# A change to a kernel

A Trainium2 kernel in raw Bass. Each change is traced through the code before it is run; then its result is given, and at the end why.

## The inputs

The reference program's inputs, by name, type and shape:

~~~text
x: float32 [8, 512, 256]
cond_1024: float32 [8, 256]
L0_cond_router_W: float32 [512, 8]
L0_cond_router_bias: float32 [8]
L0_cond_w1: float32 [256, 512]
L0_cond_w3: float32 [256, 512]
L0_cond_w2: float32 [512, 256]
L0_cond_W1e: float32 [8, 256, 256]
L0_cond_W2e: float32 [8, 256, 256]
L1_cond_Wxz: float32 [256, 256]
L1_cond_bxz: float32 [256]
L1_cond_Whz: float32 [256, 256]
L1_cond_bhz: float32 [256]
L1_cond_Wxr: float32 [256, 256]
L1_cond_bxr: float32 [256]
L1_cond_Whr: float32 [256, 256]
L1_cond_bhr: float32 [256]
L1_cond_Wxh: float32 [256, 256]
L1_cond_bxh: float32 [256]
L1_cond_Whh: float32 [256, 256]
L1_cond_bhh: float32 [256]
L1_cond_Whq: float32 [256, 256]
L1_cond_bhq: float32 [256]
~~~

## The kernel

This version passes the check below. Parts that the changes do not touch are left out, as marked.

~~~python
import concourse.bass as bass
from concourse import mybir
from contextlib import ExitStack
def moe_then_gru(nc, x, cond, router_w, router_b, w1, w3, w2, we1, we2,
                 wxz, bxz, whz, bhz, wxr, bxr, whr, bhr, wxh, bxh, whh, bhh, whq, bhq, out):
    F32 = mybir.dt.float32
    F32R = mybir.dt.float32r
    ALU = mybir.AluOpType
    ACT = mybir.ActivationFunctionType
    AX = mybir.AxisListType
    B, T, C = x.shape
    P = 128
    TS = P // B
    NT = T // TS
    KC = C // P
    HS = w1.shape[1]
    NE = we1.shape[0]
    HE = we1.shape[2]
    NSH = HS // P
    NUP = NSH + NE
    NDN = 1 + NE
    HRING = NE // 2
    NG = 4
    GW = C // NG
    Q = 32
    NI = GW // Q
    GATES = 3
    RW = GATES * GW
    TOP_K = 2
    SHARE = 1.0 / (1 + TOP_K)
    HALF = TS // 2
    ctx = ExitStack()
    with ctx:
        def sb(name, shape, dtype=F32):
            return ctx.enter_context(nc.sbuf_tensor(name, shape, dtype))
        def sem(name):
            return ctx.enter_context(nc.semaphore(name))
        x_all = sb("x_all", [P, NT, C])
        xT_all = sb("xT_all", [P, NT, KC, P])
        cond_tok = sb("cond_tok", [P, C])
        condT = sb("condT", [P, KC, P])
# ... lines 42 to 48 left out
        gru_raw = sb("gru_raw", [P, 11, KC, C])
        raw = [gru_raw[:, r, :, :] for r in range(7)]
        ordered = {r: gru_raw[:, 7 + i, :, :] for i, r in enumerate((1, 3, 5, 6))}
        we2_raw = gru_raw[:, 0:NE, :, :]
        we2_high = sb("we2_high", [P, NE, HE // P, C], F32R)
        we2_low = sb("we2_low", [P, NE, HE // P, C], F32R)
        wxT = sb("wxT", [P, KC, NG, GATES, GW])
        whT = sb("whT", [P, GATES, NI, C])
        wqT = sb("wqT", [P, NI, C])
        bias_x = sb("bias_x", [P, NG, GATES, GW])
        bias_h = sb("bias_h", [P, NG, GATES, GW])
        bias_q = sb("bias_q", [P, C])
        ident = sb("ident", [P, P])
# ... lines 62 to 85 left out
        x1T = sb("x1T", [P, KC, P])
        spent = gru_raw[:, :, :, :].rearrange("p r o c -> p (r o c)")
        xs = spent[:, 0:TS * RW].rearrange("p (t c) -> p t c", t=TS)
        spent = spent[:, TS * RW:]
        xproj = spent[:, 0:NG * RW].rearrange("p (j c) -> p j c", j=NG)
        spent = spent[:, NG * RW:]
        x_res, y_bias, y_out = (spent[:, i * C:(i + 1) * C] for i in range(3))
        yst = spent[:, 3 * C:3 * C + NI * P].rearrange("p (i t) -> p i t", i=NI)
        h0_rows = sb("h0_rows", [P, NI, Q])
        t_r = sb("t_r", [P, NI, Q])
        t_z = sb("t_z", [P, NI, Q])
        t_h = sb("t_h", [P, NI, Q])
        t_rT = sb("t_rT", [P, NI, Q])
        t_zT = sb("t_zT", [P, NI, Q])
        rhT = sb("rhT", [P, NI, B])
        h0T = sb("h0T", [P, NI, Q])
        factors = sb("factors", [P, NI, B, 2])
        terms = sb("terms", [P, NI, Q, 2])
        hist = sb("hist", [P, TS, NI, B, 2])
        bank = [ctx.enter_context(nc.psum_tensor(f"bank{i}", [P, 512], F32)) for i in range(8)]
        r_ps, zc_ps = bank[0], bank[1]
        up_ps = bank[2:5]
        dn_ps = bank[5:7]
        misc = bank[7]
        tr_ps = bank[0:4]
        lg_ps = bank[4:6]
        by_token = nc.dram_tensor("gate_inputs_by_token", [P, NG, RW], F32, kind="Internal").ap()
        ld_x = [sem(f"ld_x{h}") for h in range(2)]
        ld_router = sem("ld_router")
        ld_gru = sem("ld_gru")
        ld_bias = sem("ld_bias")
        ld_w13 = sem("ld_w13")
        ld_w2 = sem("ld_w2")
        ld_we1 = sem("ld_we1")
        ld_we2 = [sem(f"ld_we2_{part}") for part in range(3)]
        ident0 = sem("ident0")
        ident_ready = sem("ident_ready")
        consts_ready = sem("consts_ready")
        ordered_done = sem("ordered_done")
        tr_done = sem("tr_done")
        tr_act = sem("tr_act")
        tr_dve = sem("tr_dve")
        rw_zeroed = sem("rw_zeroed")
        rw_ready = sem("rw_ready")
        lg_done = sem("lg_done")
        lgT_ready = sem("lgT_ready")
        logits_done = sem("logits_done")
        logits_ready = sem("logits_ready")
        score_ready = sem("score_ready")
        gates_ready = sem("gates_ready")
        dve_setup = sem("dve_setup")
        bias_ready = sem("bias_ready")
        xT_loaded = sem("xT_loaded")
        xg_loaded = sem("xg_loaded")
        up_done = sem("up_done")
        sig_done = sem("sig_done")
        silu_done = sem("silu_done")
        shared_ready = sem("shared_ready")
        gelu_ready = sem("gelu_ready")
        dn_done = sem("dn_done")
        acc_done = sem("acc_done")
# ... lines 147 to 154 left out
        bits_set = sem("bits_set")
        we2_high_ready = sem("we2_high_ready")
        we2_split = sem("we2_split")
        xs_zeroed = sem("xs_zeroed")
        low_ready = sem("low_ready")
        seeded_r = sem("seeded_r")
        seeded_zc = sem("seeded_zc")
        hT_ready = sem("hT_ready")
        r_done = sem("r_done")
        z_done = sem("z_done")
        c_done = sem("c_done")
        tr_ready = sem("tr_ready")
        tz_ready = sem("tz_ready")
        th_ready = sem("th_ready")
        trT_done = sem("trT_done")
        tzT_done = sem("tzT_done")
        a_ready = sem("a_ready")
        thT_done = sem("thT_done")
        rhT_ready = sem("rhT_ready")
        yst_ready = sem("yst_ready")
        y_done = sem("y_done")
        kept_busy = sem("kept_busy")
        x_res_loaded = sem("x_res_loaded")
        y_bias_done = sem("y_bias_done")
        y_ready = sem("y_ready")
        out_stored = sem("out_stored")
        XG = NT * KC // 4
        TG = NT // (2 * NG)
        WORDER = [(0, "x", 0), (2, "x", 1), (4, "x", 2), (1, "h", 0), (3, "h", 1), (5, "h", 2), (6, "q", 0)]
        WSCALE = {"x": [1.0, 1.0, 1.0], "h": [1.0, 1.0, 0.5], "q": [1.0]}
        WGROUPS = [(r, kind, gate, k) for r, kind, gate in WORDER for k in range(KC)]
        NTR = XG + 1 + len(WGROUPS)
        LG_AFTER = XG + GATES * KC
        gru_w = [wxr, whr, wxz, whz, wxh, whh, whq]
        gate_bx = [bxr, bxz, bxh]
        gate_bh = [bhr, bhz, bhh]
        LDX, LDR, LDG = 16 * B, 16 * (2 + B), 16 * (7 + NG)
        LDB = 16 * (2 * GATES * 1 + 1)
        def evacuate(m):
            src = tr_ps[m % 4]
            if m < XG:
                n = 4 // KC
                return xT_all[:, m * n:(m + 1) * n, :, :].rearrange("p n k t -> p (n k t)"), src[:, 0:512], 1.0
            if m == XG:
                return condT[:, :, :].rearrange("p k t -> p (k t)"), src[:, 0:C], 1.0
            _, kind, gate, k = WGROUPS[m - XG - 1]
            s = WSCALE[kind][gate]
            if kind == "x":
                return wxT[:, k, :, gate, :], src[:, 0:C].rearrange("p (j n) -> p j n", j=NG), s
            if kind == "h":
                return whT[:, gate, k, :], src[:, 0:C], s
            return wqT[:, k, :], src[:, 0:C], s
        lgT = [a[:, :, :].rearrange("p u t -> p (u t)") for a in (hid, hid_full)]
        XP_STEP = 2
        Y_STEP = XP_STEP + KC * GATES
        OUT_STEP = 12
        UNITS = [~0, 0, ~1, 1, ~2, 2, ~3, 3] + list(range(NSH, NE))
        UP_MM = 2 * KC
        UP_COUNT1 = [1, 1, 0, 0, 0, 0, 0, 0, 0, 0, 0, 0, 0, 0, 1, 0]
        UP_COUNT2 = [4, 4, 4, 4, 3, 2, 2, 2, 2, 2, 2, 4, 4, 4, 2, 0]
        SHARED = NE
        GROUPS = [0, 1, 2, SHARED] + list(range(3, NE))
        HB = HE // P
        PARTS = [(k, part) for k in range(HB) for part in ("high high", "high low")] + [(k, "low high") for k in range(HB)]
        DN_MM = [(g, k, part) for g, e in enumerate(GROUPS)
                 for k, part in ([(k, "whole") for k in range(NSH)] if e == SHARED else PARTS)]
        DN_COUNT1 = [0, 0, 0, 0, 0, 0, 0, 0, 0, 0, 1, 1, 5, 5, 2, 4]
        DN_COUNT2 = [0, 0, 0, 0, 2, 4, 4, 4, 4, 1, 1, 0, 0, 0, 4, 8]
        def plan(counts1, counts2):
            gap1, gap2, placed = [], [], 0
            for count1, count2 in zip(counts1, counts2):
                gap1.append(range(placed, placed + count1))
                gap2.append(range(placed + count1, placed + count1 + count2))
                placed += count1 + count2
            return gap1, gap2, placed
        UP_GAP1, UP_GAP2, placed = plan(UP_COUNT1, UP_COUNT2)
        assert placed == NUP * UP_MM
        DN_GAP1, DN_GAP2, placed = plan(DN_COUNT1, DN_COUNT2)
        DN_REST = range(placed, len(DN_MM))
        ACT_GAP1 = {2: [1], 4: [3], 7: [5], 11: [7], 12: [8], 13: [9], 14: [10]}
        ACT_GAP2 = {0: [0], 2: [2], 4: [4], 8: [6], 14: [11]}
        SILU_GAP1 = {1: [(0, 0)], 3: [(1, 0)], 5: [(2, 0)], 9: [(3, 0)]}
        SILU_GAP2 = {1: [(0, 1)], 3: [(1, 1)], 5: [(2, 1)], 9: [(3, 1)]}
        LOW_GAP1 = {15: 7}
        LOW_GAP2 = {2: 0, 4: 1, 7: 2, 11: 3, 12: 4, 13: 5, 14: 6}
        ADD_GAP2 = {6: 0, 8: 1, 10: 2, 11: 3, 13: 4, 14: 5, 15: 6}
        WE2_PARTS = [slice(0, 3), slice(3, 7), slice(7, NE)]
        EARLY = 4
        SPLIT_STEP = 3
        def stages(n):
            return 0 <= n < NT, n + 2 < NT, 0 <= n + 1 < NT, 0 <= n - 1 < NT
        def iterations(eng, body):
            for n in (-2, -1, 0, 1):
                body(n, *stages(n), n + 3 < NT)
            with eng.Fori(2, NT - 3) as i:
                body(i, True, True, True, True, True)
            for n in range(NT - 3, NT + 1):
                body(n, *stages(n), n + 3 < NT)
        def dn_bank(g):
            return misc if g == NDN - 1 else dn_ps[g % 2]
        def above(n, least):
            return n >= least if isinstance(n, int) else True
        block = ctx.enter_context(nc.Block())
        @block.sync
        def _(sp):
            for h in range(2):
                for b in range(B):
                    sp.dma_start(x_all[b * TS:(b + 1) * TS, h * NT // 2:(h + 1) * NT // 2, :],
                                 x[b, h * T // 2:(h + 1) * T // 2, :].rearrange("(n t) c -> t n c", t=TS)).then_inc(ld_x[h], 16)
            sp.dma_start(rw_sb[:, :, :], router_w.rearrange("(k p) e -> p k e", p=P)).then_inc(ld_router, 16)
            sp.dma_start(rbias[:, :], router_b.rearrange("(a e) -> a e", a=1).to_broadcast([P, NE])).then_inc(ld_router, 16)
            for b in range(B):
                sp.dma_start(cond_tok[b * TS:(b + 1) * TS, :],
                             cond[b:b + 1, :].to_broadcast([TS, C])).then_inc(ld_router, 16)
            for r in range(7):
                sp.dma_start(raw[r][:, :, :], gru_w[r].rearrange("(o p) c -> p o c", p=P)).then_inc(ld_gru, 16)
            sp.wait_ge(consts_ready, 1)
            for j in range(NG):
                sp.dma_start(h0_rows[Q * j:Q * j + B, :, :], cond[:, GW * j:GW * (j + 1)].rearrange("b (i q) -> b i q", i=NI)).then_inc(ld_gru, 16)
            sp.wait_ge(tr_act, 1)
            sp.dma_start(xT_cur[:, :, :], xT_all[:, 0, :, :]).then_inc(xT_loaded, 16)
            sp.dma_start(w1_sb[:, :, :], w1.rearrange("(k p) h -> p k h", p=P)).then_inc(ld_w13, 16)
            sp.dma_start(w3_sb[:, :, :], w3.rearrange("(k p) h -> p k h", p=P)).then_inc(ld_w13, 16)
            sp.dma_start(we1_sb[:, :, :, :], we1.rearrange("e (k p) h -> p e k h", p=P)).then_inc(ld_we1, 16)
            sp.wait_ge(ordered_done, len(ordered) * KC)
            sp.wait_ge(tr_done, LG_AFTER + 1)
            for part, experts in enumerate(WE2_PARTS):
                if experts.stop > len(raw):
                    sp.wait_ge(tr_done, NTR)
                sp.dma_start(we2_raw[:, experts, :, :], we2[experts].rearrange("e (k p) c -> p e k c", p=P)).then_inc(ld_we2[part], 16)
            for gate in range(GATES):
                for dst, src in ((bias_x, gate_bx[gate]), (bias_h, gate_bh[gate])):
                    sp.dma_start(dst[:, :, gate, :], src.rearrange("(a j n) -> a j n", a=1, j=NG)
                                 .to_broadcast([P, NG, GW])).then_inc(ld_bias, 16)
            sp.dma_start(bias_q[:, :], bhq.rearrange("(a c) -> a c", a=1).to_broadcast([P, C])).then_inc(ld_bias, 16)
            sp.dma_start(w2_sb[:, :, :], w2.rearrange("(k p) c -> p k c", p=P)).then_inc(ld_w2, 16)
            def gate_rows(half, done):
                for j in range(NG):
                    src = by_token[:, j, :].rearrange("(b t) c -> b t c", b=B)[:, half * HALF:(half + 1) * HALF, :]
                    sp.dma_start(xs[Q * j:Q * j + B, half * HALF:(half + 1) * HALF, :], src).then_inc(done, 16)
            def body(n, scan, moe, proj, outs, more):
                if moe:
                    if above(n, -1):
                        sp.wait_ge(acc_done, NDN * (n + 2))
                    sp.dma_start(x_cur[:, :], x_all[:, bass.ds(n + 2, 1), :].rearrange("p a c -> p (a c)")).then_inc(xg_loaded, 16)
                    sp.wait_ge(gates_ready, 2 if above(n, EARLY - 2) else 1)
                    sp.dma_start(gates_cur[:, :], gates_all[:, bass.ds(n + 2, 1), :].rearrange("p a c -> p (a c)")).then_inc(xg_loaded, 16)
                if proj:
                    sp.wait_ge(acc_done, NDN * (n + 2))
                    sp.dma_start(x_all[:, bass.ds(n + 1, 1), :].rearrange("p a c -> p (a c)"), x1_cur[:, :]).then_inc(x1_stored, 16)
                if outs:
                    if above(n, 2):
                        sp.wait_ge(y_ready, n - 1)
                    if not proj:
                        sp.wait_ge(x1_stored, 16 * n)
                    sp.dma_start(x_res[:, :], x_all[:, bass.ds(n - 1, 1), :].rearrange("p a c -> p (a c)")).then_inc(x_res_loaded, 16)
                if proj:
                    sp.wait_ge(xp_ready, GATES * (n + 2))
                    sp.dma_start(by_token, xproj[:, :, :]).then_inc(xp_stored, 16)
                    sp.wait_ge(xp_stored, 16 * (n + 2))
# ... lines 315 to 320 left out
                if more:
                    sp.wait_ge(up_done, NUP * (n + 3))
                    sp.dma_start(xT_cur[:, :, :], xT_all[:, bass.ds(n + 3, 1), :, :].rearrange("p a k t -> p (a k) t")).then_inc(xT_loaded, 16)
                if proj:
                    if scan:
                        sp.wait_ge(seeded_zc, TS * (n + 1))
                    gate_rows(1, xs_second)
            def out_tile(n):
                return out[:, bass.ds(n * TS, TS), :]
            iterations(sp, body)
            sp.wait_ge(out_stored, 16 * NT)
        @block.gpsimd
        def _(pool):
            pool.memset(h0_rows[:, :, :], 0.0).then_inc(ident0, 1)
            pool.memset(ident[:, :], 0.0).then_inc(ident0, 1)
            pool.wait_ge(ident0, 2)
            pool.affine_select(out=ident[:, :], in_=ident[:, :], compare_op=ALU.not_equal, fill=1.0, base=0,
                               pattern=[[-1, P]], channel_multiplier=1).then_inc(ident_ready, 1)
            for e in range(NE):
                pool.memset(rank[:, e:e + 1], float(NE - e)).then_inc(ident0, 1)
            pool.memset(zeros[:, :], 0.0).then_inc(ident0, 1)
            pool.memset(factors[:, :, :, :], 0.0).then_inc(ident0, 1)
            pool.wait_ge(ident0, 2 + NE + 2)
            pool.drain().then_inc(consts_ready, 1)
            pool.wait_ge(ld_gru, LDG)
            for r, w in ordered.items():
                for o in range(KC):
                    pool.tensor_copy(w[:, o, :].rearrange("p (i j c) -> p i j c", i=NI, j=NG),
                                     raw[r][:, o, :].rearrange("p (j i c) -> p i j c", j=NG, i=NI)).then_inc(ordered_done, 1)
            pool.wait_ge(we2_split, NE)
            pool.memset(xs, 0.0).then_inc(xs_zeroed, 1)
        @block.scalar
        def _(act):
            for m in range(0, NTR, 2):
                act.wait_ge(tr_done, m + 1)
                dst, src, s = evacuate(m)
                act.activation(dst, src, ACT.Copy, scale=s).then_inc(tr_act, 1)
                if m == XG:
                    act.wait_ge(lg_done, 1)
                    act.activation(lgT[0], lg_ps[0][:, :], ACT.Copy).then_inc(lgT_ready, 1)
                if m == LG_AFTER:
                    act.wait_ge(logits_ready, 1)
                    act.activation(score[:, :, :], logits[:, :, :], ACT.Sigmoid).then_inc(score_ready, 1)
            def consume_up(n, place):
                u, ps = UNITS[place], up_ps[place % len(up_ps)]
                act.wait_ge(up_done, NUP * (n + 2) + place + 1)
                if u < 0:
                    act.activation(sig[:, ~u, :], ps[:, 0:P], ACT.Tanh, scale=0.5).then_inc(sig_done, 1)
                else:
                    if u >= 2 or above(n, -1):
                        act.wait_ge(low_ready, NE * (n + 2) + u - 1)
                    act.activation(hid_full[:, u % 2, :], ps[:, 0:2 * P], ACT.Gelu)
                    act.activation(hid_high[:, u % HRING, :], ps[:, 0:2 * P], ACT.Gelu).then_inc(gelu_ready, 1)
            def seed(n, s, ps, cols, used, done):
                if isinstance(n, int) and n == 0 and s == 0:
                    act.wait_ge(bits_set, 2)
                else:
                    act.wait_ge(used, NI * (TS * n + s))
                act.activation(ps[:, 0:cols.stop - cols.start], xs[:, s, cols], ACT.Copy).then_inc(done, 1)
            def seed_r(n, s):
                seed(n, s, r_ps, slice(0, GW), tr_ready, seeded_r)
            def seed_zc(n, s):
                seed(n, s, zc_ps, slice(GW, RW), th_ready, seeded_zc)
            def body(n, scan, moe, proj, outs, more):
                for s in range(TS):
                    after = (n, s + 1) if s + 1 < TS and scan else (n + 1, 0) if s + 1 == TS and proj else None
                    if scan:
                        act.wait_ge(r_done, TS * n + s + 1)
                        for i in range(NI):
                            act.activation(t_r[:, i, :], r_ps[:, i * Q:(i + 1) * Q], ACT.Tanh, scale=0.5).then_inc(tr_ready, 1)
                    if scan:
                        act.wait_ge(z_done, TS * n + s + 1)
                        act.activation(t_z[:, :, :].rearrange("p i q -> p (i q)"), zc_ps[:, 0:GW], ACT.Tanh, scale=0.5).then_inc(tz_ready, 1)
                    if after:
                        seed_r(*after)
# ... lines 396 to 404 left out
                    if scan:
                        act.wait_ge(c_done, TS * n + s + 1)
                        for i in range(NI):
                            act.activation(t_h[:, i, :], zc_ps[:, GW + i * Q:GW + (i + 1) * Q], ACT.Tanh, scale=-1.0).then_inc(th_ready, 1)
                    if scan and s == HALF - 2:
                        act.wait_ge(xs_second, 16 * NG * (n + 1))
                    if proj and s == TS - 2:
                        act.wait_ge(xs_first, 16 * NG * (n + 2))
                    if after:
                        seed_zc(*after)
                    if moe:
                        for u in ACT_GAP2.get(s, []):
                            consume_up(n, u)
                    if isinstance(n, int) and n == -2 and 0 <= s - SPLIT_STEP < NE:
                        e = s - SPLIT_STEP
                        for part, experts in enumerate(WE2_PARTS):
                            if e == experts.start:
                                act.wait_ge(ld_we2[part], 16)
                        act.activation(we2_high[:, e, :, :], we2_raw[:, e, :, :], ACT.Copy).then_inc(we2_high_ready, 1)
                    if proj and s == XP_STEP - 1:
                        act.wait_ge(x1T_done, n + 2)
                        act.activation(x1T[:, :, :].rearrange("p k t -> p (k t)"), misc[:, 0:C], ACT.Copy)\
                           .then_inc(x1T_ready, 1)
            iterations(act, body)
        @block.vector
        def _(dve):
            chain = [0]
            def link(ins):
                chain[0] += 1
                ins.then_inc(dve_setup, 1)
                dve.wait_ge(dve_setup, chain[0])
            dve.memset(rw_wide[:, :, :], 0.0).then_inc(rw_zeroed, 1)
            def over_tiles(a, tiles):
                return a.rearrange("p (a e) -> p a e", a=1).to_broadcast([P, tiles.stop - tiles.start, NE])
            def over_experts(a):
                return a.rearrange("p (n a) -> p n a", a=1).to_broadcast([P, a.shape[-1], NE])
            for m in range(1, NTR, 2):
                dve.wait_ge(tr_done, m + 1)
                dst, src, s = evacuate(m)
                dve.tensor_scalar(dst, src, s, None, ALU.mult).then_inc(tr_dve, 1)
                if m == XG - 1:
                    dve.wait_ge(ld_router, LDR)
                    dve.wait_ge(rw_zeroed, 1)
                    for k in range(KC):
                        dve.tensor_copy(rw_wide[:, k, 0:NE], rw_sb[:, k, :]).then_inc(rw_ready, 1)
                    dve.wait_ge(lg_done, 2)
                    dve.tensor_copy(lgT[1], lg_ps[1][:, :]).then_inc(lgT_ready, 1)
                if m == LG_AFTER - 1:
                    dve.wait_ge(logits_done, 1)
                    link(dve.tensor_copy(rbase[:, :], misc[:, NT * NE:(NT + 1) * NE]))
                    dve.tensor_tensor(logits[:, :, :], misc[:, 0:NT * NE].rearrange("p (n e) -> p n e", e=NE),
                                      over_tiles(rbase[:, :], slice(0, NT)), ALU.add).then_inc(logits_ready, 1)
            dve.wait_ge(ld_gru, LDG)
            link(dve.transpose(h0T[:, :, :].rearrange("p i q -> p (i q)"), h0_rows[:, :, :].rearrange("p i q -> p (i q)")))
            for i in range(NI):
                dve.tensor_copy(hist[:, TS - 1, i, :, 1], h0T[:, i, 0:B]).then_inc(hT_ready, 1)
            def score_tiles(tiles):
                dve.wait_ge(consts_ready, 1)
                dve.wait_ge(score_ready, 1)
                link(dve.tensor_tensor(sel[:, tiles, :], score[:, tiles, :], over_tiles(rbias[:, :], tiles), ALU.add))
            def find_best(tiles):
                link(dve.tensor_reduce(best[:, tiles], sel[:, tiles, :], AX.X, ALU.max))
                link(dve.tensor_tensor(hit[:, tiles, :], sel[:, tiles, :], over_experts(best[:, tiles]), ALU.is_equal))
                link(dve.tensor_tensor(hit[:, tiles, :], hit[:, tiles, :], over_tiles(rank[:, :], tiles), ALU.mult))
            def choose(k, tiles):
                link(dve.tensor_reduce(best[:, tiles], hit[:, tiles, :], AX.X, ALU.max))
                link(dve.tensor_tensor(first[:, tiles, :], hit[:, tiles, :], over_experts(best[:, tiles]), ALU.is_equal))
                if k == 0:
                    link(dve.tensor_copy(mask[:, tiles, :], first[:, tiles, :]))
                    link(dve.scalar_tensor_tensor(sel[:, tiles, :], first[:, tiles, :], -1e30, sel[:, tiles, :], ALU.mult, ALU.add))
                else:
                    link(dve.tensor_tensor(mask[:, tiles, :], mask[:, tiles, :], first[:, tiles, :], ALU.add))
            def sum_chosen(tiles):
                link(dve.tensor_tensor(score[:, tiles, :], score[:, tiles, :], mask[:, tiles, :], ALU.mult))
                link(dve.tensor_reduce(den[:, tiles], score[:, tiles, :], AX.X, ALU.add))
                link(dve.tensor_scalar(okay[:, tiles], den[:, tiles], 1e-9, None, ALU.is_gt))
                link(dve.tensor_scalar(rden[:, tiles], den[:, tiles], 1e-9, None, ALU.add))
                link(dve.reciprocal(rden[:, tiles], rden[:, tiles]))
                link(dve.scalar_tensor_tensor(rden[:, tiles], rden[:, tiles], SHARE, okay[:, tiles], ALU.mult, ALU.mult))
                link(dve.tensor_scalar(okay[:, tiles], okay[:, tiles], -SHARE / TOP_K, SHARE / TOP_K, ALU.mult, ALU.add))
            def make_gates(tiles):
                link(dve.tensor_tensor(score[:, tiles, :], score[:, tiles, :], over_experts(rden[:, tiles]), ALU.mult))
                link(dve.tensor_tensor(mask[:, tiles, :], mask[:, tiles, :], over_experts(okay[:, tiles]), ALU.mult))
                dve.tensor_tensor(gates_all[:, tiles, :], score[:, tiles, :], mask[:, tiles, :], ALU.add).then_inc(gates_ready, 1)
# ... lines 489 to 495 left out
            def gate_biases():
                dve.wait_ge(ld_bias, LDB)
                dve.tensor_tensor(bias_x[:, :, :, :], bias_x[:, :, :, :], bias_h[:, :, :, :], ALU.add).then_inc(bias_ready, 1)
            late = slice(EARLY, NT)
            SETUP = {(-2, 15): gate_biases, (-1, 0): lambda: score_tiles(late),
# ... lines 501 to 503 left out
            def shared_hidden(n, u, second, scan):
                ps = up_ps[UNITS.index(~u) % len(up_ps)]
                if not second:
                    dve.wait_ge(sig_done, NSH * (n + 2) + u + 1)
                    dve.scalar_tensor_tensor(sig[:, u, :], sig[:, u, :], 1.0, ps[:, 0:P], ALU.add, ALU.mult)\
                       .then_inc(silu_done, 1)
                else:
                    if not scan:
                        dve.wait_ge(silu_done, NSH * (n + 2) + u + 1)
                    dve.tensor_tensor(hid[:, u, :], sig[:, u, :], ps[:, P:2 * P], ALU.mult).then_inc(shared_ready, 1)
            def split_low(n, e):
                dve.wait_ge(gelu_ready, NE * (n + 2) + e + 1)
                dve.tensor_tensor(hid_low[:, e % HRING, :], hid_full[:, e % 2, :],
                                  hid_high[:, e % HRING, :].bitcast(F32), ALU.subtract).then_inc(low_ready, 1)
# ... lines 518 to 530 left out
            def add_bias(n, q):
                dve.wait_ge(xp_done, GATES * (n + 1) + q + 1)
                if isinstance(n, int) and n == -1:
                    dve.wait_ge(bias_ready, 1)
                else:
                    dve.wait_ge(xp_stored, 16 * (n + 1))
                    dve.wait_ge(xs_second, 16 * NG * (n + 1))
                    if q == GATES - 1:
                        dve.wait_ge(seeded_zc, TS * n + HALF)
                cols = slice(q * C, (q + 1) * C)
# ... lines 541 to 544 left out
            def finish_out(n):
                dve.wait_ge(y_done, n)
                if above(n, 2):
                    dve.wait_ge(y_ready, n - 1)
                dve.tensor_tensor(y_bias[:, :], misc[:, 0:C], bias_q[:, :], ALU.add).then_inc(y_bias_done, 1)
            def add_x1(n):
                dve.wait_ge(y_bias_done, n)
                dve.wait_ge(x_res_loaded, 16 * n)
                if above(n, 2):
                    dve.wait_ge(out_stored, 16 * (n - 1))
                dve.tensor_tensor(y_out[:, :], y_bias[:, :], x_res[:, :], ALU.add).then_inc(y_ready, 1)
# ... lines 556 to 593 left out
                    if proj and s >= XP_STEP and (s - XP_STEP) % 2 == 1 and s < Y_STEP:
                        add_bias(n, (s - XP_STEP) // 2)
                    if moe:
                        for u, second in SILU_GAP2.get(s, []):
                            shared_hidden(n, u, second, scan)
                    if outs and s == Y_STEP + NI - 1:
                        finish_out(n)
                    if outs and s == OUT_STEP:
                        add_x1(n)
                    if moe and s in LOW_GAP2:
                        split_low(n, LOW_GAP2[s])
                    if moe and s in ADD_GAP2:
                        accumulate(n, ADD_GAP2[s], scan)
                    if isinstance(n, int) and (n, s) in SETUP:
                        SETUP[n, s]()
                    if isinstance(n, int) and n == -2:
                        e = s - SPLIT_STEP
                        if 0 <= e < NE:
                            dve.wait_ge(we2_high_ready, e + 1)
                            dve.tensor_tensor(we2_low[:, e, :, :], we2_raw[:, e, :, :], we2_high[:, e, :, :].bitcast(F32), ALU.subtract)\
                               .then_inc(we2_split, 1)
            iterations(dve, body)
        @block.tensor
        def _(pe):
            pe.wait_ge(ident_ready, 1)
            pe.wait_ge(consts_ready, 1)
            def transposes(m):
                if m >= 4:
                    pe.wait_ge(tr_act if m % 2 == 0 else tr_dve, (m - 4) // 2 + 1)
                dst = tr_ps[m % 4]
                if m < XG:
                    blocks = [x_all[:, (4 * m + i) // KC, ((4 * m + i) % KC) * P:((4 * m + i) % KC + 1) * P] for i in range(4)]
                elif m == XG:
                    blocks = [cond_tok[:, k * P:(k + 1) * P] for k in range(KC)]
                else:
                    r, kind, gate, k = WGROUPS[m - XG - 1]
                    blocks = [(raw[r] if kind == "x" else ordered[r])[:, o, k * P:(k + 1) * P] for o in range(KC)]
                for i, blk in enumerate(blocks):
                    last = pe.transpose(dst[:, i * P:(i + 1) * P], blk, ident[:, :])
                last.then_inc(tr_done, 1)
            for h in range(2):
                pe.wait_ge(ld_x[h], LDX)
                for m in range(h * XG // 2, (h + 1) * XG // 2):
                    transposes(m)
            pe.wait_ge(ld_router, LDR)
            transposes(XG)
            pe.wait_ge(rw_ready, KC)
            pe.wait_ge(tr_act, XG // 2 + 1)
            pe.wait_ge(tr_dve, XG // 2)
            for h in range(2):
                for k in range(KC):
                    for j in range(NG):
                        first_tile = (h * NG + j) * TG
                        last = pe.matmul(lg_ps[h][Q * j:Q * (j + 1), :], rw_wide[:, k, :],
                                         xT_all[:, first_tile:first_tile + TG, k, :],
                                         start=(k == 0), stop=(k == KC - 1), tile_position=(0, Q * j), skip_group_check=True)
                last.then_inc(lg_done, 1)
            pe.wait_ge(ld_gru, LDG)
            for m in range(XG + 1, LG_AFTER + 1):
                transposes(m)
            for k in range(KC):
                pe.matmul(misc[:, NT * NE:(NT + 1) * NE], condT[:, k, :], rw_sb[:, KC + k, :], start=(k == 0), stop=(k == KC - 1))
            for h in range(2):
                pe.wait_ge(lgT_ready, h + 1)
                for i in range(TG):
                    last = pe.matmul(misc[:, 0:NT * NE].rearrange("p (h j i e) -> p h i j e", h=2, j=NG, i=TG)[:, h, i, :, :],
                                     lgT[h][:, i * P:(i + 1) * P],
                                     ident[:, :].rearrange("p (j q) -> p j q", j=NG)[:, :, 0:NE], start=True, stop=True)
            last.then_inc(logits_done, 1)
            pe.wait_ge(ordered_done, len(ordered) * KC)
            for m in range(LG_AFTER + 1, NTR):
                transposes(m)
            pe.wait_ge(tr_act, (NTR + 1) // 2)
            pe.wait_ge(tr_dve, NTR // 2)
            for p in (r_ps, zc_ps):
                pe.matmul(p[:, 0:2 * GW], zeros[:, :], zeros[:, 0:2 * GW], start=True, stop=True).then_inc(bits_set, 1)
            def up(n, m):
                place, half, k = m // UP_MM, m % UP_MM // KC, m % KC
                u, ring = UNITS[place], len(up_ps)
                if m % UP_MM == 0:
                    if place == 0:
                        pe.wait_ge(xT_loaded, 16 * (n + 3))
                        if isinstance(n, int) and n == -2:
                            pe.wait_ge(ld_w13, 32)
                            pe.wait_ge(ld_we1, 16)
                    if place >= ring:
                        before = UNITS[place - ring]
                        if before < 0:
                            pe.wait_ge(shared_ready, NSH * (n + 2) + ~before + 1)
                        else:
                            pe.wait_ge(gelu_ready, NE * (n + 2) + before + 1)
                    elif above(n, -1):
                        pe.wait_ge(gelu_ready, NE * (n + 1) + UNITS[place - ring] + 1)
                if u < 0:
                    w = (w1_sb, w3_sb)[half][:, k, ~u * P:(~u + 1) * P]
                else:
                    w = we1_sb[:, u, k, half * P:(half + 1) * P]
                last = pe.matmul(up_ps[place % ring][:, half * P:(half + 1) * P], w, xT_cur[:, k, :],
                                 start=(k == 0), stop=(k == KC - 1))
                if m % UP_MM == UP_MM - 1:
                    last.then_inc(up_done, 1)
            def down(n, m):
                g, k, part = DN_MM[m]
                e, ps = GROUPS[g], dn_bank(g)
                first = m == 0 or DN_MM[m - 1][0] != g
                last = m + 1 == len(DN_MM) or DN_MM[m + 1][0] != g
                if first:
                    if g == 0 and above(n, -1):
# ... lines 702 to 722 left out
            def free_misc(n, proj, outs):
                if outs:
                    pe.wait_ge(y_bias_done, n)
                elif proj:
                    pe.wait_ge(xp_ready, GATES * (n + 2))
                else:
                    pe.wait_ge(logits_ready, 1)
            def transpose_x1(n):
                pe.wait_ge(acc_done, NDN * (n + 2))
                for k in range(KC):
                    last = pe.transpose(misc[:, k * P:(k + 1) * P], x1_cur[:, k * P:(k + 1) * P], ident[:, :])
                last.then_inc(x1T_done, 1)
            def project(n, q, k):
                if k == 0:
                    if q == 0:
                        pe.wait_ge(x1T_ready, n + 2)
                    if q > 0 or above(n, 0):
                        pe.wait_ge(xp_ready, GATES * (n + 1) + q)
                last = pe.matmul(misc[:, 0:C], x1T[:, k, :],
                                 wxT[:, k, :, :, :].rearrange("p j g c -> p (j g c)")[:, q * C:(q + 1) * C],
                                 start=(k == 0), stop=(k == KC - 1))
                if k == KC - 1:
                    last.then_inc(xp_done, 1)
            def output(n, i, proj):
                if i == 0:
                    pe.wait_ge(yst_ready, n)
                    if proj:
                        pe.wait_ge(xp_ready, GATES * (n + 2))
                    else:
                        pe.wait_ge(y_bias_done, n - 1)
                last = pe.matmul(misc[:, 0:C], yst[:, i, :], wqT[:, i, :], start=(i == 0), stop=(i == NI - 1))
                if i == NI - 1:
                    last.then_inc(y_done, 1)
            def gate_product(ps, col, gate, lhsT, i):
                for j in reversed(range(NG)):
                    last = pe.matmul(ps[Q * j:Q * j + B, col:col + GW], lhsT[:, i, :],
                                     whT[:, gate, i, j * GW:(j + 1) * GW], start=False, stop=(i == NI - 1),
                                     tile_position=(0, Q * j), skip_group_check=True)
                return last
            def keep_busy(count):
                for _ in range(count):
                    pe.matmul(up_ps[0][:, 0:2 * P], zeros[:, :], w1_sb[:, 0, 0:2 * P], start=True, stop=True).then_inc(kept_busy, 1)
            def body(n, scan, moe, proj, outs, more):
                for s in range(TS):
# ... lines 767 to 788 left out
                    if moe:
                        for m in UP_GAP1[s]:
                            up(n, m)
                        for m in DN_GAP1[s]:
                            down(n, m)
                    elif scan and not (proj and XP_STEP - 1 <= s < Y_STEP or Y_STEP <= s < Y_STEP + NI):
                        keep_busy(1)
                    if scan:
                        for i in range(NI):
                            pe.wait_ge(rhT_ready, g + i + 1)
                            if i == 0:
                                pe.wait_ge(tz_ready, TS * n + s + 1)
                            last = gate_product(zc_ps, GW, 2, rhT, i)
                        last.then_inc(c_done, 1)
                    if moe:
                        for m in UP_GAP2[s]:
                            up(n, m)
                        for m in DN_GAP2[s]:
                            if DN_MM[m] == (NDN - 1, *PARTS[0]):
                                free_misc(n, proj, outs)
                            down(n, m)
                    elif scan:
                        keep_busy(2)
            iterations(pe, body)
_INS = ['x', 'cond_1024', 'L0_cond_router_W', 'L0_cond_router_bias', 'L0_cond_w1', 'L0_cond_w3', 'L0_cond_w2',
# ... lines 814 to 816 left out
def kernel(**inputs):
    import numpy as np
    import concourse.bacc as bacc
    from concourse.bass_utils import run_bass_kernel_spmd
    nc = bacc.Bacc("TRN2", target_bir_lowering=False, num_devices=1)
    arrays, args = {}, []
    for name in _INS:
        a = np.ascontiguousarray(inputs[name])
        arrays[f"in_{name}"] = a
        args.append(nc.dram_tensor(f"in_{name}", a.shape, mybir.dt.from_np(a.dtype), kind="ExternalInput").ap())
    args.append(nc.dram_tensor("out_0", arrays["in_x"].shape, mybir.dt.float32, kind="ExternalOutput").ap())
    moe_then_gru(nc, *args)
    r = run_bass_kernel_spmd(nc, [arrays], core_ids=[0])
    return r.results[0]["out_0"]
~~~

## The check

Each version is built for the chip and then run in the instruction-level simulator with its race detector on. The run must end, and the outputs must be finite and agree with the reference within bounds. A version can fail by a data race, a semaphore race, a deadlock, NaN or inf, wrong values, a read of memory that it has not written, or a refusal by the build. The simulator fills memory that was never written with NaN and refuses most reads of bytes that still belong to an earlier tile. The race detector takes semaphore waits and drains, with what follows from them, as order. Queue order serves between TensorE's matmuls and transposes, except in the row-tile case below; on another engine it does not order a compute instruction's write after an earlier compute instruction's read, whatever the distance. It also counts as data races, when nothing orders them, two engines on one PSUM bank and 32-partition quadrant, reads included; two matmuls from different row tiles of one tiling mode into one bank and quadrant; and two Pool instructions in which different Q7 cores both read or both write the same 16 partitions, the cores being counted from each operand's start partition. A wait on an engine's compute instruction covers its earlier compute instructions. Most reads of SBUF or PSUM bytes last written under another tensor's name are refused, padding included.

## Change 1, to the kernel above

~~~diff
--- before.py
+++ after.py
@@ -113,6 +113,7 @@
         ld_x = [sem(f"ld_x{h}") for h in range(2)]
         ld_router = sem("ld_router")
         ld_gru = sem("ld_gru")
+        ld_h0 = sem("ld_h0")
         ld_bias = sem("ld_bias")
         ld_w13 = sem("ld_w13")
         ld_w2 = sem("ld_w2")
@@ -182,22 +183,27 @@
         TG = NT // (2 * NG)
         WORDER = [(0, "x", 0), (2, "x", 1), (4, "x", 2), (1, "h", 0), (3, "h", 1), (5, "h", 2), (6, "q", 0)]
         WSCALE = {"x": [1.0, 1.0, 1.0], "h": [1.0, 1.0, 0.5], "q": [1.0]}
-        WGROUPS = [(r, kind, gate, k) for r, kind, gate in WORDER for k in range(KC)]
-        NTR = XG + 1 + len(WGROUPS)
-        LG_AFTER = XG + GATES * KC
+        W_X, W_REST = ([(kind, r, gate, k) for r, kind, gate in WORDER if (kind == "x") == is_x for k in range(KC)]
+                       for is_x in (True, False))
+        X_HALVES = [[("tokens", i) for i in range(h * XG // 2, (h + 1) * XG // 2)] for h in range(2)]
+        TR = X_HALVES[0] + W_X + X_HALVES[1] + [("cond",)] + W_REST
+        NTR = len(TR)
+        W_X_END = XG // 2 + len(W_X)
+        LG_FROM = TR.index(("cond",))
+        LG_AFTER = LG_FROM + 4
         gru_w = [wxr, whr, wxz, whz, wxh, whh, whq]
         gate_bx = [bxr, bxz, bxh]
         gate_bh = [bhr, bhz, bhh]
-        LDX, LDR, LDG = 16 * B, 16 * (2 + B), 16 * (7 + NG)
-        LDB = 16 * (2 * GATES * 1 + 1)
+        LDX, LDR, LDG, LDH, LDB = 16 * B, 16 * (2 + B), 16 * len(gru_w), 16 * NG, 16 * (2 * GATES + 1)
         def evacuate(m):
             src = tr_ps[m % 4]
-            if m < XG:
-                n = 4 // KC
-                return xT_all[:, m * n:(m + 1) * n, :, :].rearrange("p n k t -> p (n k t)"), src[:, 0:512], 1.0
-            if m == XG:
+            kind = TR[m][0]
+            if kind == "tokens":
+                i, n = TR[m][1], 4 // KC
+                return xT_all[:, i * n:(i + 1) * n, :, :].rearrange("p n k t -> p (n k t)"), src[:, 0:512], 1.0
+            if kind == "cond":
                 return condT[:, :, :].rearrange("p k t -> p (k t)"), src[:, 0:C], 1.0
-            _, kind, gate, k = WGROUPS[m - XG - 1]
+            _, _, gate, k = TR[m]
             s = WSCALE[kind][gate]
             if kind == "x":
                 return wxT[:, k, :, gate, :], src[:, 0:C].rearrange("p (j n) -> p j n", j=NG), s
@@ -257,27 +263,30 @@
         block = ctx.enter_context(nc.Block())
         @block.sync
         def _(sp):
-            for h in range(2):
+            def load_x(h):
                 for b in range(B):
                     sp.dma_start(x_all[b * TS:(b + 1) * TS, h * NT // 2:(h + 1) * NT // 2, :],
                                  x[b, h * T // 2:(h + 1) * T // 2, :].rearrange("(n t) c -> t n c", t=TS)).then_inc(ld_x[h], 16)
+            load_x(0)
+            for r in range(7):
+                sp.dma_start(raw[r][:, :, :], gru_w[r].rearrange("(o p) c -> p o c", p=P)).then_inc(ld_gru, 16)
+            load_x(1)
             sp.dma_start(rw_sb[:, :, :], router_w.rearrange("(k p) e -> p k e", p=P)).then_inc(ld_router, 16)
             sp.dma_start(rbias[:, :], router_b.rearrange("(a e) -> a e", a=1).to_broadcast([P, NE])).then_inc(ld_router, 16)
             for b in range(B):
                 sp.dma_start(cond_tok[b * TS:(b + 1) * TS, :],
                              cond[b:b + 1, :].to_broadcast([TS, C])).then_inc(ld_router, 16)
-            for r in range(7):
-                sp.dma_start(raw[r][:, :, :], gru_w[r].rearrange("(o p) c -> p o c", p=P)).then_inc(ld_gru, 16)
             sp.wait_ge(consts_ready, 1)
             for j in range(NG):
-                sp.dma_start(h0_rows[Q * j:Q * j + B, :, :], cond[:, GW * j:GW * (j + 1)].rearrange("b (i q) -> b i q", i=NI)).then_inc(ld_gru, 16)
+                sp.dma_start(h0_rows[Q * j:Q * j + B, :, :],
+                             cond[:, GW * j:GW * (j + 1)].rearrange("b (i q) -> b i q", i=NI)).then_inc(ld_h0, 16)
             sp.wait_ge(tr_act, 1)
             sp.dma_start(xT_cur[:, :, :], xT_all[:, 0, :, :]).then_inc(xT_loaded, 16)
             sp.dma_start(w1_sb[:, :, :], w1.rearrange("(k p) h -> p k h", p=P)).then_inc(ld_w13, 16)
             sp.dma_start(w3_sb[:, :, :], w3.rearrange("(k p) h -> p k h", p=P)).then_inc(ld_w13, 16)
             sp.dma_start(we1_sb[:, :, :, :], we1.rearrange("e (k p) h -> p e k h", p=P)).then_inc(ld_we1, 16)
             sp.wait_ge(ordered_done, len(ordered) * KC)
-            sp.wait_ge(tr_done, LG_AFTER + 1)
+            sp.wait_ge(tr_done, W_X_END)
             for part, experts in enumerate(WE2_PARTS):
                 if experts.stop > len(raw):
                     sp.wait_ge(tr_done, NTR)
@@ -355,7 +364,7 @@
                 act.wait_ge(tr_done, m + 1)
                 dst, src, s = evacuate(m)
                 act.activation(dst, src, ACT.Copy, scale=s).then_inc(tr_act, 1)
-                if m == XG:
+                if m == LG_FROM:
                     act.wait_ge(lg_done, 1)
                     act.activation(lgT[0], lg_ps[0][:, :], ACT.Copy).then_inc(lgT_ready, 1)
                 if m == LG_AFTER:
@@ -442,7 +451,7 @@
                 dve.wait_ge(tr_done, m + 1)
                 dst, src, s = evacuate(m)
                 dve.tensor_scalar(dst, src, s, None, ALU.mult).then_inc(tr_dve, 1)
-                if m == XG - 1:
+                if m == LG_FROM - 1:
                     dve.wait_ge(ld_router, LDR)
                     dve.wait_ge(rw_zeroed, 1)
                     for k in range(KC):
@@ -454,7 +463,7 @@
                     link(dve.tensor_copy(rbase[:, :], misc[:, NT * NE:(NT + 1) * NE]))
                     dve.tensor_tensor(logits[:, :, :], misc[:, 0:NT * NE].rearrange("p (n e) -> p n e", e=NE),
                                       over_tiles(rbase[:, :], slice(0, NT)), ALU.add).then_inc(logits_ready, 1)
-            dve.wait_ge(ld_gru, LDG)
+            dve.wait_ge(ld_h0, LDH)
             link(dve.transpose(h0T[:, :, :].rearrange("p i q -> p (i q)"), h0_rows[:, :, :].rearrange("p i q -> p (i q)")))
             for i in range(NI):
                 dve.tensor_copy(hist[:, TS - 1, i, :, 1], h0T[:, i, 0:B]).then_inc(hT_ready, 1)
@@ -621,25 +630,30 @@
                 if m >= 4:
                     pe.wait_ge(tr_act if m % 2 == 0 else tr_dve, (m - 4) // 2 + 1)
                 dst = tr_ps[m % 4]
-                if m < XG:
-                    blocks = [x_all[:, (4 * m + i) // KC, ((4 * m + i) % KC) * P:((4 * m + i) % KC + 1) * P] for i in range(4)]
-                elif m == XG:
+                kind = TR[m][0]
+                if kind == "tokens":
+                    blocks = [x_all[:, b // KC, b % KC * P:(b % KC + 1) * P] for b in range(4 * TR[m][1], 4 * TR[m][1] + 4)]
+                elif kind == "cond":
                     blocks = [cond_tok[:, k * P:(k + 1) * P] for k in range(KC)]
                 else:
-                    r, kind, gate, k = WGROUPS[m - XG - 1]
+                    _, r, _, k = TR[m]
                     blocks = [(raw[r] if kind == "x" else ordered[r])[:, o, k * P:(k + 1) * P] for o in range(KC)]
                 for i, blk in enumerate(blocks):
                     last = pe.transpose(dst[:, i * P:(i + 1) * P], blk, ident[:, :])
                 last.then_inc(tr_done, 1)
-            for h in range(2):
-                pe.wait_ge(ld_x[h], LDX)
-                for m in range(h * XG // 2, (h + 1) * XG // 2):
-                    transposes(m)
-            pe.wait_ge(ld_router, LDR)
-            transposes(XG)
+            for m in range(LG_FROM + 1):
+                if TR[m] == X_HALVES[0][0]:
+                    pe.wait_ge(ld_x[0], LDX)
+                elif TR[m] == W_X[0]:
+                    pe.wait_ge(ld_gru, LDG)
+                elif TR[m] == X_HALVES[1][0]:
+                    pe.wait_ge(ld_x[1], LDX)
+                elif TR[m] == ("cond",):
+                    pe.wait_ge(ld_router, LDR)
+                transposes(m)
             pe.wait_ge(rw_ready, KC)
-            pe.wait_ge(tr_act, XG // 2 + 1)
-            pe.wait_ge(tr_dve, XG // 2)
+            pe.wait_ge(tr_act, LG_FROM // 2 + 1)
+            pe.wait_ge(tr_dve, (LG_FROM + 1) // 2)
             for h in range(2):
                 for k in range(KC):
                     for j in range(NG):
@@ -648,19 +662,18 @@
                                          xT_all[:, first_tile:first_tile + TG, k, :],
                                          start=(k == 0), stop=(k == KC - 1), tile_position=(0, Q * j), skip_group_check=True)
                 last.then_inc(lg_done, 1)
-            pe.wait_ge(ld_gru, LDG)
-            for m in range(XG + 1, LG_AFTER + 1):
+            pe.wait_ge(ordered_done, len(ordered) * KC)
+            for m in range(LG_FROM + 1, LG_AFTER + 1):
                 transposes(m)
             for k in range(KC):
                 pe.matmul(misc[:, NT * NE:(NT + 1) * NE], condT[:, k, :], rw_sb[:, KC + k, :], start=(k == 0), stop=(k == KC - 1))
+            pe.wait_ge(lgT_ready, 2)
             for h in range(2):
-                pe.wait_ge(lgT_ready, h + 1)
                 for i in range(TG):
                     last = pe.matmul(misc[:, 0:NT * NE].rearrange("p (h j i e) -> p h i j e", h=2, j=NG, i=TG)[:, h, i, :, :],
                                      lgT[h][:, i * P:(i + 1) * P],
                                      ident[:, :].rearrange("p (j q) -> p j q", j=NG)[:, :, 0:NE], start=True, stop=True)
             last.then_inc(logits_done, 1)
-            pe.wait_ge(ordered_done, len(ordered) * KC)
             for m in range(LG_AFTER + 1, NTR):
                 transposes(m)
             pe.wait_ge(tr_act, (NTR + 1) // 2)
~~~

### Trace

**Step 1. The diff in order.**
- Adds semaphore `ld_h0`.
- Replaces `WGROUPS` with `W_X`, `W_REST`, `X_HALVES`, `TR`; sets `NTR`, `W_X_END`, `LG_FROM`, `LG_AFTER`, `LDG`, `LDH`; rewrites `evacuate` (banks 0-3).
- SP: loads x half 0, seven `raw` tensors, x half 1, router; h0 rows count on `ld_h0`; the we2 loads wait for `tr_done >= W_X_END`.
- ACT and DVE: the lg hooks move to `LG_FROM` and `LG_FROM - 1`; the h0 transpose waits for `ld_h0`.
- PE: one loop over `TR` up to `LG_FROM`, new `tr_act`/`tr_dve` thresholds, `ordered_done` earlier, one `lgT_ready` wait.

**Step 2. Numbers.** The 16 entries of the count lists fit TS=16, B=8. The up counts sum to 3+45=48 = NUP·2·KC. `UNITS` has NE+4 entries, and NSH=4, NE=8 give KC=2, C=256. The lg matmul fills 512 columns with TG·128, so TG=4, NT=32, XG=16. `TR` is 8 token groups (m 0-7), 6 x weights (8-13), 8 token groups (14-21), cond (22), and 8 of h and q (23-30). NTR=31, W_X_END=14, LG_FROM=22, LG_AFTER=26. Semaphore targets: LDG=112, LDH=64, LDB=112.

**Step 3. Do the tuples unpack correctly?** `W_X` entries are `(kind, r, gate, k)`. `evacuate` takes `_, _, gate, k` and `transposes` takes `_, r, _, k`; both match. Tokens i=8 at m=14 reads b=32..35, thus x tiles 16 and 17, and evacuates to `xT_all[:, 16:18]`. i=15 ends at tile 31. The x groups write `wxT[:, k, :, gate, :]` from `src[:, 0:C]`, two blocks of 128 columns, all written. Destinations are unchanged, only their order.

**Step 4. Parity of the hooks.** ACT runs even m, so it meets 22 and 26. DVE runs odd m, so it meets 21 and 25. All four hooks fire.

**Step 5. PE loop, first to last trip.** m=0 waits for `ld_x[0]` at 128. m=8 equals `W_X[0]` and waits for `ld_gru` at 112, all seven loads. m=14 waits for `ld_x[1]`, m=22 for `ld_router`. Bank reuse at m=8 (bank 0, last m=4) needs `tr_act >= 3`, which ACT gives after m=4. At m=21 `tr_dve >= 9` is m=17. At m=22 `tr_act >= 10` is m=18. Each bank has been read out before it is overwritten.

**Step 6. Logit matmuls.** `tr_act >= LG_FROM // 2 + 1` is 12, and the evens 0..22 number 12. `tr_dve >= 11` covers the odds 1..21. All of `xT_all` and `condT` are therefore evacuated. `rw_ready >= 2` comes from DVE after m=21, behind `ld_router` and `rw_zeroed`. The four matmuls differ in column tile only and write different quadrants of banks 4 and 5. ACT reads bank 4 after `lg_done` 1 while PE works in bank 5; DVE reads bank 5 after `lg_done` 2. The Trainium skill's PSUM page makes a shared bank and quadrant the collision condition; here they differ.

**Step 7. Can the engines block each other around m=22..30?** After lg, PE waits for `ordered_done >= 8`. Pool supplies it behind `ld_gru >= 112` and its own setup, neither depending on PE. m=23 needs `tr_dve` 10, m=24 `tr_act` 11, m=25 `tr_dve` 11, m=26 `tr_act` 12: all already guaranteed by the waits before lg. ACT does lgT[0] after `lg_done` 1, then m=24. DVE does lgT[1], then m=23. PE reaches `lgT_ready >= 2`, which both have supplied or can supply, and issues the logits. DVE, after m=25, waits for `logits_done`. ACT, after incrementing for m=26, waits for `logits_ready`. PE's m=27..30 need `tr_dve` 12, `tr_act` 13, `tr_dve` 13, `tr_act` 14, the last being m=26, incremented before ACT stops. The chain drains.

**Step 8. Is `lgT_ready` ambiguous?** It has two incrementers, one from ACT and one from DVE. The only wait is at the total of 2, so it needs both. Both lgT reads follow it.

**Step 9. misc bank.** The base matmul writes columns 256..263, the logits 0..255. Its later `start=True` clears bits, not data, by the PSUM page, and the base group has ended. DVE reads misc after `logits_done`, on the last of these matmuls. The remaining transposes use banks 0-3. Nothing accesses misc beside PE.

**Step 10. Do the we2 loads overwrite live weights?** `we2_raw` is rows 0..7 of `gru_raw`. Rows 0, 2, 4 are read by PE at m=8..13; `tr_done >= 14` is m=13 complete. The DMA page says nothing orders two DMAs except the completion semaphore; the old contents' writes are covered, since PE and Pool both waited for all 112. Rows 1, 3, 5, 6 are read by Pool, and SP waits for `ordered_done >= 8`, all eight copies. Parts `0:3` and `3:7` touch rows 0-6 only. Row 7 is `ordered[1]`, read at m=23,24; the part with stop 8 exceeds 7 and waits for `tr_done >= 31`. The earlier start is safe. Bias and w2 loads still follow that 31 wait.

**Step 11. h0.** Pool's memset and the drain precede `consts_ready`, SP waits for it, then four DMAs raise `ld_h0` by 64. DVE waits for exactly 64, before `dve.transpose`. The padding rows are ordered by the same chain. Pool's copies no longer wait for h0, which they do not read.

**Step 12. x_all and xT_cur.** `tr_act >= 1` still means tokens 0, since `TR[0]` is `("tokens", 0)`; that gives tile 0 of `xT_all`. Later reads of `x_all` tiles 16-31 by SP follow `tr_done >= 31`, hence PE's wait for `ld_x[1]`. The `x1_stored` write to tile 0 waits for `acc_done`, after every transpose.

**Step 13. Banks after setup.** `up_ps` is banks 2-4 and `dn_ps` is 5-6. PE waits for `tr_act >= 16` (evens 0..30) and `tr_dve >= 15` first, so ACT and DVE are past the lg copies and the last evacuations. The seed matmuls into banks 0 and 1 come after the same waits.

**Step 14. Left-out lines.** Parts of `body`, `down`, `accumulate` and `add_bias` are not shown; the diff changes none of them. No printed line still uses `WGROUPS`. Storage does not grow, and one semaphore is added.

**Step 15. Weighing.** No fault was followed to an end. The riskiest new access is the we2 DMA over raw rows 0, 2, 4 while transposes continue. It is closed by `sp.wait_ge(tr_done, W_X_END)` at 14 with `ordered_done` at 8. The forecast is a pass; the remaining doubt lies in the lines not printed.

Verdict before the run: it passes the check (chance of passing: 94 in 100).

### Result

The version passed the check.

## Why change 1 passed

A near version failed with a semaphore race:

~~~text
SemaphoreRace: DVE (I-1981) increments semaphore 122:lgT_ready from 1 to 2 and is not ordered after PE (I-5007)'s wait for it >= 1, which can be met by Activation (I-371) (incremented it to 1) and also by this update: on hardware the wait may pass after either.
~~~

From that version to this one:

~~~diff
--- before.py
+++ after.py
@@ -668,6 +668,6 @@
             for k in range(KC):
                 pe.matmul(misc[:, NT * NE:(NT + 1) * NE], condT[:, k, :], rw_sb[:, KC + k, :], start=(k == 0), stop=(k == KC - 1))
+            pe.wait_ge(lgT_ready, 2)
             for h in range(2):
-                pe.wait_ge(lgT_ready, h + 1)
                 for i in range(TG):
                     last = pe.matmul(misc[:, 0:NT * NE].rearrange("p (h j i e) -> p h i j e", h=2, j=NG, i=TG)[:, h, i, :, :],
~~~

The weak point is `lgT_ready`, which ACT and DVE both increment. With `pe.wait_ge(lgT_ready, h + 1)`, the first wait (>= 1) could be met by either engine. The message says so: Activation's update took it to 1, and DVE's increment from 1 to 2 is not ordered after PE's wait. If DVE came first, PE could read `lgT[0]` unwritten (not run). `pe.wait_ge(lgT_ready, 2)` needs both increments. The ambiguity rule comes from the message; the count comes from the code.

The kernel before the change also had `h + 1`, but earlier waits protected it. Transposes 17 to 22 came before it. Transpose 21 waited for `tr_dve` 9, DVE's evacuation 17, which follows its `lgT[1]` copy in program order. Transpose 22 waited for `tr_act` 10, evacuation 18, after ACT's `lgT[0]` copy. Both increments were therefore done.

The reordering leaves transposes 23 to 26 there. They need at most `tr_dve` 11 (evacuation 21) and `tr_act` 12 (evacuation 22), both issued before the `lgT` copies. That cover is gone, so the single wait for 2 carries the order.

On a chip. No chip run of this version is shown, and a pass in the simulator leaves that open.

The trace in hindsight. The forecast was right. Step 8 decided it: two incrementers, one wait at the total. Step 7 had the thresholds 10 to 12 that show the old cover gone, but did not draw that conclusion, and step 15 ranked the we2 loads as the riskiest access instead.

Step 6 is false in "differ in column tile only": the moving operand changes too, starting at tile `(h * NG + j) * TG`. The quadrants are still disjoint, so its finding stands.

Step 14 set aside left-out lines. The pass settles its doubt about them for the simulator.

To carry over. When work between a shared semaphore's increments and a staged wait on it is reordered, check whether slot-reuse waits that had been ordering both engines' increments before that wait still do so; if not, an increment that is ordered neither after the staged wait nor after the increments it counted, and that can meet the wait in place of one of them, races with it, and a wait for the full total tells that both have happened.
